# A change to a kernel

A Trainium2 kernel in raw Bass. Each change is traced through the code before it is run; then its result is given, and at the end why.

## The inputs

From the reference program:

~~~python
kernel_name = 'mk_adaln_d1_jaxref_r4_69b49a'
~~~

The reference program's inputs, by name, type and shape:

~~~text
L0_attn_out: float32 [4, 2048, 256]
L0_attn_Ww: float32 [256, 256]
L0_attn_Wr: float32 [256, 256]
L0_attn_decay: float32 [4]
L0_attn_log_alpha: float32 [4]
L0_ffn_w1_w: float32 [1024, 256]
L0_ffn_w1_s: float32 [1024]
L0_ffn_w2_w: float32 [1024, 256]
L0_ffn_w2_s: float32 [1024]
L0_ffn_h1_w: float32 [1024, 1024]
L0_ffn_h1_s: float32 [1024]
L0_ffn_h2_w: float32 [1024, 1024]
L0_ffn_h2_s: float32 [1024]
L0_ffn_w3_w: float32 [256, 1024]
L0_ffn_w3_s: float32 [256]
L0_c: float32 [4, 256]
L0_wmod: float32 [256, 1536]
~~~

## The kernel

This version passes the check below. Parts that the changes do not touch are left out, as marked.

~~~python
from contextlib import ExitStack
import numpy as np
import concourse.bass as bass
from concourse import mybir
F32 = mybir.dt.float32
F32R = mybir.dt.float32r
I32 = mybir.dt.int32
ACT = mybir.ActivationFunctionType
ALU = mybir.AluOpType
AX = mybir.AxisListType
P = 128
B, T, D = 4, 2048, 256
H, DH, C = 4, 64, 64
HID = 1024
KT = D // P
HK = HID // P
NB = 2
NG = B // NB
NP = NB * (H // 2)
STEPS = (T // P) * NG
TOK = NB * P
LEVELS = 6
HB = C // 2
EPS = 1e-5
# ... lines 25 to 28 left out
BLOCKS = BLK_W3 + HK * KT
SLOT = 8
SLOTS = BLOCKS // SLOT
STAGES = 4
EARLY = 2 * STAGES
CO_ID, CO_EYE = 0, P
CO_MASK = CO_EYE + HB
CO_UP = CO_MASK + LEVELS * C
CO_DIST = CO_UP + C
CO_TURN = CO_DIST + 1
CO_ROW = CO_TURN + P
CO_BLK = CO_ROW + P
CO_E = CO_BLK + 2
CO_N = CO_E + 1
# ... lines 43 to 62 left out
def selectors():
    return np.repeat(np.eye(B, dtype=np.float32), P, axis=1)
def half(k):
    return slice(C * k, C * k + C)
def adaln_block(nc, x, wts, wv, wr, wmod, cT, scales, s3, decay, const, sel, out):
    pow_dram = nc.dram_tensor("decay_powers", (H, P), F32, kind="Internal").ap()
    with ExitStack() as ctx:
        def sb(name, shape, dt=F32, c=ctx):
            return c.enter_context(nc.sbuf_tensor(name, [P] + list(shape), dt))
        def sem(name):
            return ctx.enter_context(nc.semaphore(name))
        def sems(name, n):
            return [sem(f"{name}{i}") for i in range(n)]
        duo = [ctx.enter_context(nc.psum_tensor(f"duo{i}", [P, 2, 512], F32)) for i in range(2)]
        solo = [ctx.enter_context(nc.psum_tensor(f"solo{i}", [P, 512], F32)) for i in range(2)]
        mlp = [ctx.enter_context(nc.psum_tensor(f"mlp{i}", [P, 512], F32)) for i in range(2)]
        w_hi = sb("w_hi", [BLOCKS, P], F32R)
        wv_sb = sb("wv_sb", [KT, D])
        wr_sb = sb("wr_sb", [KT, D])
        con = sb("con", [CO_N])
        scale_sb = sb("scale_sb", [4, HK])
        mods = sb("mods", [B, 4, D])
# ... lines 85 to 89 left out
        head_decay = sb("head_decay", [H // 2, 2, C])
        tail_decay = sb("tail_decay", [H])
        chunk_decay = sb("chunk_decay", [H // 2])
        minus_half = sb("minus_half", [NB * H])
        flag_i = sb("flag_i", [1], I32)
        state = [sb(f"state{g}", [NP, DH]) for g in range(NG)]
        rT = [sb(f"rT{g}", [NP, P + 1]) for g in range(NG)]
        xin = sb("xin", [NB, D])
        x_in = sem("x_in")
        decay_in, const_in, c_in, small_in, wst_in = sem("decay_in"), sem("const_in"), sem("c_in"), sem("small_in"), sems("wst_in", STAGES)
        hi_done, diff_done, row_done, gate_done, spread = sem("hi_done"), sem("diff_done"), sem("row_done"), sem("gate_done"), sems("spread", 2)
        exp_ready, gamma_mid, gamma_ready, pow_ready = sem("exp_ready"), sem("gamma_mid"), sem("gamma_ready"), sem("pow_ready")
        pow_turned, pow_row, pow_out, pow_in, pow_full = sem("pow_turned"), sem("pow_row"), sem("pow_out"), sem("pow_in"), sem("pow_full")
        flag_col, flag_row, flag_max, flag_set = sem("flag_col"), sem("flag_row"), sem("flag_max"), sem("flag_set")
        silu_done, mod_full, mod_spread, col_full = sem("silu_done"), sem("mod_full"), sem("mod_spread"), sem("col_full")
        pool_done = sem("pool_done")
        with ExitStack() as tmp:
            wst = [sb(f"wst{s}", [SLOT * P], F32, tmp) for s in range(STAGES)]
            diff = sb("diff", [SLOT * P], F32, tmp)
            wmod_sb = sb("wmod_sb", [KT, 6 * D], F32, tmp)
            cT_sb = sb("cT_sb", [KT, B], F32, tmp)
            scT = sb("scT", [KT, B], F32, tmp)
            s3_sb = sb("s3_sb", [D], F32, tmp)
            sel_sb = sb("sel_sb", [B, P], F32, tmp)
            row = sb("row", [4, D], F32, tmp)
            sgn = sb("sgn", [2, D], F32, tmp)
            mag = sb("mag", [2, D], F32, tmp)
            NPAIR = H // 2
            dec = sb("dec", [NPAIR + H + NPAIR], F32, tmp)
            gam = sb("gam", [NPAIR + H + NPAIR], F32, tmp)
            edec = sb("edec", [NPAIR + H + NPAIR], F32, tmp)
            powers = sb("powers", [H], F32, tmp)
            pow_row_sb = sb("pow_row_sb", [P], F32, tmp)
            hank = sb("hank", [H, C], F32, tmp)
            slot_diff = sb("slot_diff", [SLOTS], F32, tmp)
            any_diff = sb("any_diff", [1], F32, tmp)
            row_diff = sb("row_diff", [1], F32, tmp)
            DEC_PAIR, DEC_ALL, DEC_ALPHA = slice(0, NPAIR), slice(NPAIR, NPAIR + H), slice(NPAIR + H, NPAIR + H + NPAIR)
            with nc.Block() as block:
                @block.sync
                def _(sp):
                    sp.dma_start(dec[:], decay).then_inc(decay_in, 16)
                    sp.dma_start(con[:], const).then_inc(const_in, 16)
                    sp.dma_start(xin[:], x[0:NB, 0:P, :].rearrange("b p d -> p b d")).then_inc(x_in, 16)
                    for s in range(STAGES):
                        sp.dma_start(wst[s][:], wts[s]).then_inc(wst_in[s], 16)
                    def load_slot(u, s):
                        sp.wait_ge(diff_done, u - STAGES + 1)
                        src = wts[u] if isinstance(u, int) else wts[bass.ds(u, 1)].rearrange("a p n -> (a p) n")
                        sp.dma_start(wst[s][:], src).then_inc(wst_in[s], 16)
                    with sp.Fori(1, SLOTS // STAGES) as i:
                        for s in range(STAGES):
                            load_slot(STAGES * i + s, s)
                    for u in range(SLOTS // STAGES * STAGES, SLOTS):
                        load_slot(u, u % STAGES)
                @block.scalar
                def _(act):
                    for dst, src in ((cT_sb[:], cT), (wmod_sb[:], wmod)):
                        act.dma_start(dst, src).then_inc(c_in, 16)
                    for dst, src in ((s3_sb[0:B], s3), (sel_sb[0:B], sel.rearrange("b (a p) -> b a p", p=P)), (scale_sb[:], scales),
                                     (wv_sb[:], wv), (wr_sb[:], wr)):
                        act.dma_start(dst, src).then_inc(small_in, 16)
                    act.wait_ge(c_in, 2 * 16)
                    act.activation(scT[:], cT_sb[:], ACT.Silu).then_inc(silu_done, 1)
                    act.wait_ge(pow_row, 1)
                    act.dma_start(pow_dram, pow_row_sb[0:H, :]).then_inc(pow_out, 16)
                    act.wait_ge(pow_out, 16)
                    for c in range(2):
                        shifted = bass.AP(pow_dram.tensor, pow_dram.offset, [[1, C], [P, H], [1, C]])
                        act.dma_start(hank[half(c)], shifted).then_inc(pow_in, 16)
                    def high(u, s, i):
                        act.wait_ge(wst_in[s], 16 * i + 16)
                        act.copy(w_hi[:, bass.ds(SLOT * u, SLOT), :], wst[s][:].rearrange("p (b n) -> p b n", n=P)).then_inc(hi_done, 1)
                    def rest():
                        for b in range(B):
                            act.wait_ge(mod_spread, b + 1)
                            act.copy(mods[:, b, 0:2, :], duo[b % 2][:, 0, :].rearrange("p (k d) -> p k d", k=2)).then_inc(spread[0], 1)
                    with act.Fori(0, EARLY // STAGES) as i:
                        for s in range(STAGES):
                            high(STAGES * i + s, s, i)
                    rest()
                    with act.Fori(EARLY // STAGES, SLOTS // STAGES) as i:
                        for s in range(STAGES):
                            high(STAGES * i + s, s, i)
                    for u in range(SLOTS // STAGES * STAGES, SLOTS):
                        high(u, u % STAGES, u // STAGES)
                @block.gpsimd
                def _(pool):
                    pool.wait_ge(decay_in, 16)
                    pool.wait_ge(const_in, 16)
                    pool.tensor_scalar(edec[:, 0:NPAIR + H], dec[:, 0:NPAIR + H], -1.0, None, ALU.mult).then_inc(pool_done, 1)
                    pool.tensor_copy(edec[:, DEC_ALPHA], dec[:, DEC_ALPHA]).then_inc(pool_done, 1)
                    pool.memset(chunk_decay[:], float(C)).then_inc(pool_done, 1)
                    pool.wait_ge(pool_done, 3)
                    pool.tensor_tensor(gam[:], con[:, CO_E:CO_E + 1].to_broadcast([P, 2 * NPAIR + H]), edec[:], ALU.pow).then_inc(exp_ready, 1)
                    pool.wait_ge(gamma_ready, 1)
                    pool.tensor_tensor(powers[:], gam[:, DEC_ALL], con[:, CO_DIST:CO_DIST + 1].to_broadcast([P, H]), ALU.pow).then_inc(pow_ready, 1)
                    pool.tensor_tensor(chunk_decay[:], gam[:, DEC_PAIR], chunk_decay[:], ALU.pow)
                    pool.memset(minus_half[:], -0.5)
                    for g in range(NG):
                        pool.memset(state[g][:], 0.0)
                        pool.memset(rT[g][:], 0.0)
                @block.vector
                def _(dve):
                    dve.wait_ge(exp_ready, 1)
                    dve.tensor_scalar(gam[:, 0:NPAIR + H], gam[:, 0:NPAIR + H], 1.0, None, ALU.add).then_inc(gamma_mid, 1)
                    dve.wait_ge(gamma_mid, 1)
                    dve.reciprocal(gam[:, 0:NPAIR + H], gam[:, 0:NPAIR + H]).then_inc(gamma_ready, 1)
                    dve.wait_ge(pow_turned, 1)
                    dve.tensor_copy(pow_row_sb[0:H, :], solo[1][0:H, 0:P]).then_inc(pow_row, 1)
                    def differs(u, s):
                        dve.wait_ge(hi_done, u + 1)
                        if not isinstance(u, int) or u > 0:
                            dve.wait_ge(diff_done, u)
                        dve.scalar_tensor_tensor(diff[:], wst[s][:], 1.0,
                                                 w_hi[:, bass.ds(SLOT * u, SLOT), :].bitcast(F32).rearrange("p b n -> p (b n)"),
                                                 ALU.mult, ALU.not_equal, accum_out=slot_diff[:, bass.ds(u, 1)]).then_inc(diff_done, 1)
                    def tables():
                        dve.wait_ge(pow_full, 2)
                        near_pow = solo[0][:, 0:H * C].rearrange("p (k n) -> p k n", n=C)
                        for k in range(LEVELS):
                            m = con[:, CO_MASK + k * C:CO_MASK + (k + 1) * C]
                            dve.tensor_tensor(level_mask[:, k].rearrange("p e q n -> p (e q) n"), near_pow, m.unsqueeze(1).to_broadcast([P, H, C]), ALU.mult)
                        up = con[:, CO_UP:CO_UP + C].unsqueeze(1).to_broadcast([P, NPAIR, C])
                        for e in range(2):
                            for b in range(NB):
                                dve.tensor_tensor(intra_mask[:, e, b], near_pow[:, e * NPAIR:(e + 1) * NPAIR, :], up, ALU.mult)
                            dve.tensor_copy(tail_decay[:].rearrange("p (q e) -> p e q", e=2)[:, e, :], near_pow[:, e * NPAIR:(e + 1) * NPAIR, C - 1])
                            for c in range(2):
                                row_pow = solo[1][half(e), e * NPAIR * C:(e + 1) * NPAIR * C].rearrange("p (q n) -> p q n", n=C)
                                dve.tensor_copy(head_decay[half(e), :, c, :], row_pow)
                    def modulation():
                        lo_bank, mid_bank, hi_bank = duo[0][0:B, 0, :], duo[0][0:B, 1, :], duo[1][0:B, 0, :]
                        dve.wait_ge(mod_full, 1)
                        dve.tensor_copy(row[0:B, 0, :], lo_bank[:, 0:D])
                        dve.tensor_scalar(row[0:B, 1, :], lo_bank[:, D:2 * D], 1.0, None, ALU.add)
                        dve.tensor_copy(row[0:B, 2, :], mid_bank[:, 0:D])
                        dve.tensor_copy(row[0:B, 3, :], hi_bank[:, D:2 * D]).then_inc(row_done, 1)
                        g = row[0:B, 2:4, :]
                        dve.wait_ge(row_done, 1)
                        dve.tensor_scalar(sgn[0:B], g, 0.0, 2.0, ALU.is_ge, ALU.mult)
                        dve.scalar_tensor_tensor(mag[0:B], g, -1.0, g, ALU.mult, ALU.max).then_inc(gate_done, 1)
                        dve.wait_ge(gate_done, 1)
                        dve.tensor_scalar(sgn[0:B], sgn[0:B], -1.0, None, ALU.add)
                        dve.tensor_scalar(mag[0:B], mag[0:B], 0.25, None, ALU.max).then_inc(gate_done, 1)
                        dve.wait_ge(gate_done, 2)
                        dve.tensor_tensor(g, mag[0:B], sgn[0:B], ALU.mult).then_inc(gate_done, 1)
                        dve.wait_ge(gate_done, 3)
                        dve.wait_ge(small_in, 5 * 16)
                        dve.tensor_tensor(row[0:B, 3, :], row[0:B, 3, :], s3_sb[0:B, :], ALU.mult).then_inc(gate_done, 1)
                        dve.wait_ge(col_full, 1)
                        for k in range(KT):
                            dve.tensor_copy(sbm[:, k, :], mlp[0][:, B * k:B * k + B])
                            dve.tensor_scalar(cb1[:, k, :], mlp[0][:, B * (KT + k):B * (KT + k + 1)], 1.0, None, ALU.add)
                    def rest():
                        for b in range(B):
                            dve.wait_ge(mod_spread, b + 1)
                            dve.tensor_copy(mods[:, b, 2:4, :], duo[b % 2][:, 1, :].rearrange("p (k d) -> p k d", k=2)).then_inc(spread[1], 1)
                        for h in range(NPAIR):
                            dve.tensor_scalar(wr_sb[:, h, :], wr_sb[:, h, :], gam[:, NPAIR + H + h:NPAIR + H + h + 1], None, ALU.mult)
                    modulation()
                    for u in range(STAGES):
                        differs(u, u)
                    tables()
                    with dve.Fori(1, EARLY // STAGES) as i:
                        for s in range(STAGES):
                            differs(STAGES * i + s, s)
                    rest()
                    with dve.Fori(EARLY // STAGES, SLOTS // STAGES) as i:
                        for s in range(STAGES):
                            differs(STAGES * i + s, s)
                    for u in range(SLOTS // STAGES * STAGES, SLOTS):
                        differs(u, u % STAGES)
                    dve.wait_ge(diff_done, SLOTS)
                    dve.tensor_reduce(any_diff[:], slot_diff[:], AX.X, ALU.max).then_inc(flag_col, 1)
                    dve.wait_ge(flag_row, 1)
                    dve.tensor_reduce(row_diff[0:1, :], mlp[1][0:1, 0:P], AX.X, ALU.max).then_inc(flag_max, 1)
                    dve.wait_ge(flag_max, 1)
                    dve.tensor_scalar(flag_i[0:1, :], row_diff[0:1, :], 0.0, None, ALU.is_gt).then_inc(flag_set, 1)
                @block.tensor
                def _(pe):
                    pe.wait_ge(pow_ready, 1)
                    pe.transpose(solo[1][0:H, 0:P], powers[:], con[:, CO_ID:CO_ID + P]).then_inc(pow_turned, 1)
                    pe.wait_ge(silu_done, 1)
                    for i, bank in enumerate((duo[0][0:B, 0, :], duo[0][0:B, 1, :], duo[1][0:B, 0, :])):
                        for k in range(KT):
                            mm = pe.matmul(bank, scT[:, k, :], wmod_sb[:, k, 2 * D * i:2 * D * (i + 1)], start=k == 0, stop=k == KT - 1)
                    mm.then_inc(mod_full, 1)
                    for q in range(2 * KT):
                        for k in range(KT):
                            mm = pe.matmul(mlp[0][:, B * q:B * q + B], wmod_sb[:, k, 3 * D + q * P:3 * D + (q + 1) * P],
                                           scT[:, k, :], start=k == 0, stop=k == KT - 1)
                    mm.then_inc(col_full, 1)
                    pe.wait_ge(pow_in, 32)
                    flat = hank[:].rearrange("p h n -> p (h n)")
                    pe.matmul(solo[0][:, 0:H * C], con[:, CO_TURN:CO_TURN + P], flat, start=True, stop=True).then_inc(pow_full, 1)
                    pe.matmul(solo[1][:, 0:H * C], con[:, CO_ROW:CO_ROW + P], flat, start=True, stop=True).then_inc(pow_full, 1)
                    pe.wait_ge(gate_done, 4)
                    for b in range(B):
                        if b >= 2:
                            for i in range(2):
                                pe.wait_ge(spread[i], b - 1)
                        for i in range(2):
                            mm = pe.matmul(duo[b % 2][:, i, :], sel_sb[0:B, b, :], row[0:B, 2 * i:2 * i + 2, :].rearrange("p k d -> p (k d)"),
                                           start=True, stop=True)
                        mm.then_inc(mod_spread, 1)
                    pe.wait_ge(flag_col, 1)
                    pe.transpose(mlp[1][0:1, 0:P], any_diff[:], con[:, CO_ID:CO_ID + P]).then_inc(flag_row, 1)
        main(nc, ctx, sb, sem, sems, locals())
def main(nc, ctx, sb, sem, sems, env):
    (x, wts, out, duo, solo, mlp, w_hi, wv_sb, wr_sb, con, scale_sb, ca1, sa, ga, gbs, cb1, sbm, level_mask, intra_mask,
     head_decay, tail_decay, chunk_decay, minus_half, flag_i, state, rT, xin, x_in, const_in) = (env[k] for k in (
        "x", "wts", "out", "duo", "solo", "mlp", "w_hi", "wv_sb", "wr_sb", "con", "scale_sb", "ca1", "sa", "ga", "gbs", "cb1", "sbm",
        "level_mask", "intra_mask", "head_decay", "tail_decay", "chunk_decay", "minus_half", "flag_i", "state", "rT",
        "xin", "x_in", "const_in"))
    ident = con[:, CO_ID:CO_ID + P]
    st1 = sb("st1", [NB, 6])
    mv1 = sb("mv1", [NB, 2])
    ve1 = sb("ve1", [NB])
    rstd1 = sb("rstd1", [NB])
    h = sb("h", [NB, D])
# ... lines 311 to 338 left out
    xh = sb("xh", [KT, TOK], F32R)
    xl = sb("xl", [KT, TOK], F32R)
    gate = [sb(f"gate{i}", [TOK]) for i in range(2)]
    full = [sb(f"full{i}", [TOK]) for i in range(2)]
    y = sb("y", [NB, D])
    w_full = sb("w_full", [SLOT, P])
    act_hi = [sb(f"act_hi{i}", [HK, TOK], F32R) for i in range(2)]
    act_lo = [sb(f"act_lo{i}", [HK, TOK], F32R) for i in range(2)]
    ln1_stats, ln1_mv, ln1_ve, ln1_rstd = sem("ln1_stats"), sem("ln1_mv"), sem("ln1_ve"), sem("ln1_rstd")
    h_mid, h_ready, sq_ready, ss_ready = sem("h_mid"), sem("h_ready"), sem("sq_ready"), sem("ss_ready")
    ss_floor, rinv_ready, r_ready, gah_ready, base_ready = (sem(k) for k in (
        "ss_floor", "rinv_ready", "r_ready", "gah_ready", "base_ready"))
    hT_full, hT_ready, rT_full, rT_carry, rT_ready = (sem(k) for k in ("hT_full", "hT_ready", "rT_full", "rT_carry", "rT_ready"))
    v_full, v_ready, kg_full, kg_ready = sem("v_full"), sem("v_ready"), sem("kg_full"), sem("kg_ready")
# ... lines 353 to 368 left out
    layers = [(name, m) for name in ("l1", "l2", "l3") for m in range(HK)]
# ... lines 370 to 377 left out
    def put_after(item, *new):
        at = mixed.index(item) + 1
        mixed[at:at] = new
    put_after(("l1", 1), ("turn", 0))
    put_after(("upd", 1), ("keys", 0))
    put_after(("upd", 2), ("intra", 0))
    for k in range(1, LEVELS - 1):
        put_after(("upd", k), ("turn", k))
    next_norm = {("turn", 2): "stats", ("turn", 3): "norm", ("turn", 4): "unit"}
    def walk(part, now_on, pre=None):
        has_att, has_mlp, has_y, has_next = now_on
        for name, k in mixed:
            if name == "y":
                if has_y:
                    part(name, k)
            elif name in ("l1", "l2", "l3", "ln2"):
                if has_mlp:
                    part(name, k)
            elif has_att:
                part(name, k)
            if has_next and pre and (name, k) in next_norm:
                pre(next_norm[name, k])
    ALL = (True, True, True, True)
    def run(eng, step):
        step(0, 0, 0, (True, False, False, True))
        step(1, 1, 0, (True, True, False, True))
        step(2, 0, 1, ALL)
        with eng.Fori(2, STEPS // 2) as i:
            step(2 * i - 1, 1, i - 1, ALL)
            step(2 * i, 0, i, ALL)
        step(STEPS - 1, 1, STEPS // 2 - 1, (True, True, True, False))
        step(STEPS, 0, STEPS // 2, (False, True, True, False))
        step(STEPS + 1, 1, STEPS // 2, (False, False, True, False))
    def after(eng, semaphore, value):
        if not isinstance(value, int) or value > 0:
            eng.wait_ge(semaphore, value)
    def tokens(dram, g, t):
        rows = slice(t * P, (t + 1) * P) if isinstance(t, int) else bass.ds(t * P, P)
        return dram[g * NB:(g + 1) * NB, rows, :].rearrange("b p d -> p b d")
    def pairs(ap):
        return ap.rearrange("p (q n) -> p q n", q=NP)
    def grams(e):
        return duo[1][:, e, 0:NP * (C + 1)].rearrange("p (q n) -> p q n", n=C + 1)
    def nth(n, k):
        return HK * n - (HK - 1 - k)
    blocks = [(q, c, e) for q in range(NP) for c, e in ((0, 0), (1, 1), (0, 1), (1, 0))]
    tiles = [(q, e, c) for e in range(2) for q in range(NP) for c in range(2)]
    def of_head(ap):
        return ap.rearrange("p (k n) -> p k n", n=HB)
    pair_of = [(b, hp) for b in range(NB) for hp in range(H // 2)]
    UNITS = 3 * HK + 2 * NB
    unit = {key: u for u, key in enumerate(layers)} | {("y", b): 3 * HK + 2 * b for b in range(NB)}
    def units_done(m, u):
        return UNITS * m - (UNITS - 1 - u)
    with nc.Block() as block:
        @block.sync
        def _(sp):
            def load(parts):
                for dst, blk, count in parts:
                    sp.dma_start(w_full[:, dst:dst + count, :],
                                 wts[blk // SLOT].rearrange("p (b n) -> p b n", n=P)[:, blk % SLOT:blk % SLOT + count, :]).then_inc(w_in, 32 // len(parts))
            def load_layers(m):
                for k in range(HK):
                    if k == 0:
                        after(sp, y_full[NB - 1], m - 1)
                    else:
                        sp.wait_ge(l_full[0], nth(m, k - 1))
                    load([(KT * i, w + KT * k, KT) for i, w in enumerate((BLK_W1, BLK_W2))])
                for i, w in ((1, BLK_H1), (2, BLK_H2)):
                    for k in range(HK):
                        if k == 0:
                            sp.wait_ge(l_full[i - 1], nth(m, HK - 1))
                        else:
                            sp.wait_ge(l_full[i], nth(m, k - 1))
                        load([(0, w + HK * k, HK)])
            def load_last(m):
                for k in range(NB):
                    if k == 0:
                        sp.wait_ge(l_full[2], nth(m, HK - 1))
                    else:
                        sp.wait_ge(y_full[k - 1], m)
                    load([(0, BLK_W3, SLOT)])
                    sp.wait_ge(y_half[k], m)
                    load([(0, BLK_W3 + SLOT, SLOT)])
            def program(general):
                run(sp, lambda *args: step(general, *args))
            def step(general, n, g, t, now_on):
                has_att, has_mlp, has_y, has_next = now_on
                if has_next:
                    sp.wait_ge(base_ready, n + 1)
                    sp.dma_start(xin[:], tokens(x, 1 - g, t + g)).then_inc(x_in, 16)
                if has_y:
                    if general:
                        load_last(n - 1)
                    sp.wait_ge(y_ready, n - 1)
                    sp.dma_start(tokens(out, g, t - 1), y[:]).then_inc(y_out, 16)
                if has_mlp and general:
                    load_layers(n)
            any_low = sp.value_load(flag_i[0:1, 0:1], min_val=0, max_val=1)
            with sp.If(any_low > 0):
                program(True)
            with sp.Else():
                program(False)
            sp.wait_ge(y_out, 16 * STEPS)
        @block.gpsimd
        def _(pool):
            def rsqrt(dst, src, done):
                pool.tensor_tensor(dst[:], src[:], minus_half[:, 0:src.shape[1]], ALU.pow).then_inc(done, 1)
            def pre(name, nxt):
                if name == "stats":
                    pool.wait_ge(ln1_ve, nxt)
                    rsqrt(rstd1, ve1, ln1_rstd)
                if name == "norm":
                    pool.wait_ge(ss_floor, nxt)
                    rsqrt(rinv, ssm, rinv_ready)
            def residual(g, nxt, now):
                pool.wait_ge(h_ready, nxt)
                pool.tensor_tensor(gah[:], h[:], ga[:, g * NB:(g + 1) * NB, :], ALU.mult).then_inc(gah_ready, 1)
                pool.wait_ge(gah_ready, nxt)
                if now is not None:
                    pool.wait_ge(x1_ready, now)
                pool.tensor_tensor(base[:], xin[:], gah[:], ALU.add).then_inc(base_ready, 1)
            def step(n, g, t, now_on):
                now, has_next = n + 1, now_on[3]
                def part(name, k):
                    if name == "start":
                        pool.wait_ge(rT_ready, now)
                        pool.tensor_tensor(rg[:].rearrange("p (b q) n -> p b q n", b=NB),
                                           rT[g][:, :, 1:P + 1].rearrange("p (b q) n -> p b q n", b=NB),
                                           head_decay[:].rearrange("p q c n -> p q (c n)").unsqueeze(1).to_broadcast([P, NB, H // 2, P]),
                                           ALU.mult).then_inc(rg_ready, 1)
                    if name == "gram" or (name == "mi" and k < LEVELS - 1):
                        level = k + 1
                        if level == 1:
                            pool.wait_ge(gram_ready, now)
                        if level >= 3:
                            pool.wait_ge(mi_full[level - 2], now)
                        pool.tensor_tensor(lv[level % 2][:].rearrange("p e (b q) n -> p e b (q n)", b=NB),
                                           gram[:].rearrange("p e (b q) n -> p e b (q n)", b=NB),
                                           level_mask[:, level].rearrange("p e q n -> p e (q n)").unsqueeze(2).to_broadcast([P, 2, NB, P]),
                                           ALU.mult).then_inc(lv_ready[level], 1)
                    if name == "attn_out":
                        pool.wait_ge(ln2_ve, now)
                        rsqrt(rstd2, ve2, ln2_rstd)
                        if has_next:
                            residual(1 - g, n + 2, now)
                walk(part, now_on, lambda name: pre(name, n + 2))
            pre("stats", 1)
            pre("norm", 1)
            residual(0, 1, None)
            run(pool, step)
        @block.scalar
        def _(act):
            def step(n, g, t, now_on):
                now = n + 1
                def part(name, k):
                    if name == "start":
                        act.wait_ge(hT_full, now)
                        act.copy(hT[:].rearrange("p k b n -> p (k b n)"), duo[0][:, 0, :]).then_inc(hT_ready, 1)
                    if name == "values":
                        act.wait_ge(v_full, now)
                        act.copy(v[:].rearrange("p b n -> p (b n)"), solo[0][:]).then_inc(v_ready, 1)
                    if name == "gram":
                        act.wait_ge(gram_full, now)
# ... lines 542 to 544 left out
                    if name == "mi":
                        act.wait_ge(mi_full[k], now)
                        act.copy(mi[:].rearrange("p k n -> p (k n)"), duo[0][:, 0, 0:2 * NP * HB]).then_inc(mi_ready[k], 1)
                    if name == "turn":
                        act.wait_ge(inv_t_ready[k], now)
# ... lines 550 to 574 left out
                    if name == "l1":
# ... lines 576 to 580 left out
                        for j in ([k - 1] if k > 0 else []) + ([k] if k == HK - 1 else []):
                            act.wait_ge(prod_ready, nth(n, j))
                            act.copy(act_hi[0][:, j, :], full[j % 2][:]).then_inc(l1_hi, 1)
                    if name in ("l2", "l3"):
                        layer = 1 if name == "l2" else 2
                        act.wait_ge(l_full[layer], nth(n, k))
                        if k >= 2:
                            act.wait_ge(l_ready[layer], nth(n, k - 2))
                        else:
                            act.wait_ge(l_ready[layer - 1], nth(n, HK - 2 + k))
                        s = scale_sb[:, layer + 1, k:k + 1]
                        act.activation(full[k % 2][:], mlp[k % 2][:, 0:TOK], ACT.Gelu, scale=s)
                        act.activation(act_hi[layer % 2][:, k, :], mlp[k % 2][:, 0:TOK], ACT.Gelu, scale=s).then_inc(l_act[layer], 1)
                walk(part, now_on)
            run(act, step)
        @block.vector
        def _(dve):
            def norm_stats(src, st, mv, ve, count, stats_done, mv_done, ve_done):
                for b in range(NB):
                    ins = dve.bn_stats(st[:, b, :], src[:, b, :])
                ins.then_inc(stats_done, 1)
                dve.wait_ge(const_in, 16)
                dve.wait_ge(stats_done, count)
                for b in range(NB):
                    ins = dve.bn_aggr(mv[:, b, :], st[:, b, :])
                ins.then_inc(mv_done, 1)
                dve.wait_ge(mv_done, count)
                dve.tensor_scalar(ve[:], mv[:, :, 1], EPS, None, ALU.add).then_inc(ve_done, 1)
            def pre(name, g, nxt):
                if name == "stats":
                    dve.wait_ge(x_in, 16 * nxt)
                    norm_stats(xin, st1, mv1, ve1, nxt, ln1_stats, ln1_mv, ln1_ve)
                if name == "norm":
                    dve.wait_ge(ln1_rstd, nxt)
                    after(dve, base_ready, nxt - 1)
                    for b in range(NB):
                        ins = dve.scalar_tensor_tensor(h[:, b, :], xin[:, b, :], mv1[:, b, 0:1], ca1[:, g * NB + b, :], ALU.subtract, ALU.mult)
                    ins.then_inc(h_mid, 1)
                    dve.wait_ge(h_mid, nxt)
                    for b in range(NB):
                        ins = dve.scalar_tensor_tensor(h[:, b, :], h[:, b, :], rstd1[:, b:b + 1], sa[:, g * NB + b, :], ALU.mult, ALU.add)
                    ins.then_inc(h_ready, 1)
                    dve.wait_ge(h_ready, nxt)
                    dve.tensor_tensor(r[:], h[:], h[:], ALU.mult).then_inc(sq_ready, 1)
                    dve.wait_ge(sq_ready, nxt)
                    dve.tensor_reduce(ss[:], r[:].rearrange("p b (h d) -> p (b h) d", h=H), AX.X, ALU.add).then_inc(ss_ready, 1)
                    dve.wait_ge(ss_ready, nxt)
                    dve.tensor_scalar(ssm[:], ss[:], 1e-24, None, ALU.max).then_inc(ss_floor, 1)
                if name == "unit":
                    dve.wait_ge(rinv_ready, nxt)
                    dve.tensor_tensor(r[:].rearrange("p b (h d) -> p (b h) d", h=H), h[:].rearrange("p b (h d) -> p (b h) d", h=H),
                                      rinv[:].unsqueeze(2).to_broadcast([P, NB * H, DH]), ALU.mult).then_inc(r_ready, 1)
            def step(n, g, t, now_on):
                now = n + 1
                def low_part(layer, k):
                    dve.tensor_tensor(act_lo[layer % 2][:, k, :], full[k % 2][:], act_hi[layer % 2][:, k, :].bitcast(F32),
                                      ALU.subtract).then_inc(l_ready[layer], 1)
                def part(name, k):
# ... lines 639 to 706 left out
                    if name == "l1":
# ... lines 708 to 710 left out
                        up, s = mlp[k % 2][:, TOK:2 * TOK], scale_sb[:, 1, k:k + 1]
                        dve.scalar_tensor_tensor(full[k % 2][:], up, s, gate[k % 2][:], ALU.mult, ALU.mult).then_inc(prod_ready, 1)
                        for j in ([k - 1] if k > 0 else []) + ([k] if k == HK - 1 else []):
                            dve.wait_ge(l1_hi, nth(n, j))
# ... lines 715 to 719 left out
                    if name == "y":
                        m = n - 1
                        dve.wait_ge(y_full[k], m)
                        if k == 0:
                            after(dve, y_out, 16 * (m - 1))
                        dve.tensor_tensor(y[:, k, :], mlp[k][:, 0:D], gbs[:, g * NB + k, :], ALU.mult).then_inc(y_mid[k], 1)
                        dve.wait_ge(y_mid[k], m)
                        ins = dve.tensor_tensor(y[:, k, :], y[:, k, :], x1[g][:, k, :], ALU.add)
                        if k == NB - 1:
                            ins.then_inc(y_ready, 1)
                walk(part, now_on, lambda name: pre(name, 1 - g, n + 2))
            for name in ("stats", "norm", "unit"):
                pre(name, 0, 1)
            run(dve, step)
        @block.tensor
        def _(pe):
            def program(general):
                run(pe, lambda *args: step(general, *args))
            def step(general, n, g, t, now_on):
                now = n + 1
                def weights_in(m, u):
                    pe.wait_ge(w_in, 32 * units_done(m, u))
                def product(dst, w, parts, is_first, is_last):
                    for i, part in enumerate(parts):
                        general_ops = (w[1], part.bitcast(F32)) if general else (w[0], part)
                        mm = pe.matmul(dst, *general_ops, start=is_first and i == 0, stop=is_last and i == 1)
                    return mm
# ... lines 747 to 901 left out
                        pe.wait_ge(xn2_ready, n)
                        for kt in range(KT):
                            for b in range(NB):
                                mm = pe.transpose(solo[1][:, (kt * NB + b) * P:(kt * NB + b + 1) * P], xn2[:, b, kt * P:(kt + 1) * P], ident)
                        mm.then_inc(h2T_full, 1)
                walk(part, now_on)
            any_low = pe.value_load(flag_i[0:1, 0:1], min_val=0, max_val=1)
            with pe.If(any_low > 0):
                program(True)
            with pe.Else():
                program(False)
INPUTS = ("x", "wts", "wv", "wr", "wmod", "cT", "scales", "s3", "decay", "const", "sel")
def kernel(**inputs):
# ... lines 915 to 917 left out
    def turned(w):
        o, i = w.shape
        return w.reshape(o // P, P, i // P, P).transpose(3, 0, 2, 1).reshape(P, -1, P)
# ... lines 921 to 940 left out
    aps = [nc.dram_tensor(f"in_{k}", arrays[k].shape, F32, kind="ExternalInput").ap() for k in INPUTS]
    out = nc.dram_tensor("out_y", (B, T, D), F32, kind="ExternalOutput").ap()
# ... lines 943 to 946 left out
~~~

## The check

Each version is built for the chip and then run in the instruction-level simulator with its race detector on. The run must end, and the outputs must be finite and agree with the reference within bounds. A version can fail by a data race, a semaphore race, a deadlock, NaN or inf, wrong values, a read of memory that it has not written, or a refusal by the build. The simulator fills memory that was never written with NaN and refuses most reads of bytes that still belong to an earlier tile.

## Change 1, to the kernel above

~~~diff
--- before.py
+++ after.py
@@ -95,6 +95,14 @@
         state = [sb(f"state{g}", [NP, DH]) for g in range(NG)]
         rT = [sb(f"rT{g}", [NP, P + 1]) for g in range(NG)]
         xin = sb("xin", [NB, D])
+        with ExitStack() as early:
+            wst = [sb(f"wst{s}", [SLOT * P], F32, early) for s in range(STAGES)]
+            diff = sb("diff", [SLOT * P], F32, early)
+        act_hi = [sb(f"act_hi{i}", [HK, TOK], F32R) for i in range(2)]
+        act_lo = [sb(f"act_lo{i}", [HK, TOK], F32R) for i in range(2)]
+        slot_diff = sb("slot_diff", [SLOTS])
+        any_diff = sb("any_diff", [1])
+        row_diff = sb("row_diff", [1])
         x_in = sem("x_in")
         decay_in, const_in, c_in, small_in, wst_in = sem("decay_in"), sem("const_in"), sem("c_in"), sem("small_in"), sems("wst_in", STAGES)
         hi_done, diff_done, row_done, gate_done, spread = sem("hi_done"), sem("diff_done"), sem("row_done"), sem("gate_done"), sems("spread", 2)
@@ -103,9 +111,21 @@
         flag_col, flag_row, flag_max, flag_set = sem("flag_col"), sem("flag_row"), sem("flag_max"), sem("flag_set")
         silu_done, mod_full, mod_spread, col_full = sem("silu_done"), sem("mod_full"), sem("mod_spread"), sem("col_full")
         pool_done = sem("pool_done")
+        def load_slot(sp, u):
+            if u >= STAGES:
+                sp.wait_ge(diff_done, u - STAGES + 1)
+            sp.dma_start(wst[u % STAGES][:], wts[u]).then_inc(wst_in[u % STAGES], 16)
+        def high_part(act, u):
+            act.wait_ge(wst_in[u % STAGES], 16 * (u // STAGES + 1))
+            act.copy(w_hi[:, SLOT * u:SLOT * (u + 1), :], wst[u % STAGES][:].rearrange("p (b n) -> p b n", n=P)).then_inc(hi_done, 1)
+        def differs(dve, u):
+            dve.wait_ge(hi_done, u + 1)
+            if u > 0:
+                dve.wait_ge(diff_done, u)
+            dve.scalar_tensor_tensor(diff[:], wst[u % STAGES][:], 1.0,
+                                     w_hi[:, SLOT * u:SLOT * (u + 1), :].bitcast(F32).rearrange("p b n -> p (b n)"),
+                                     ALU.mult, ALU.not_equal, accum_out=slot_diff[:, u:u + 1]).then_inc(diff_done, 1)
         with ExitStack() as tmp:
-            wst = [sb(f"wst{s}", [SLOT * P], F32, tmp) for s in range(STAGES)]
-            diff = sb("diff", [SLOT * P], F32, tmp)
             wmod_sb = sb("wmod_sb", [KT, 6 * D], F32, tmp)
             cT_sb = sb("cT_sb", [KT, B], F32, tmp)
             scT = sb("scT", [KT, B], F32, tmp)
@@ -121,9 +141,6 @@
             powers = sb("powers", [H], F32, tmp)
             pow_row_sb = sb("pow_row_sb", [P], F32, tmp)
             hank = sb("hank", [H, C], F32, tmp)
-            slot_diff = sb("slot_diff", [SLOTS], F32, tmp)
-            any_diff = sb("any_diff", [1], F32, tmp)
-            row_diff = sb("row_diff", [1], F32, tmp)
             DEC_PAIR, DEC_ALL, DEC_ALPHA = slice(0, NPAIR), slice(NPAIR, NPAIR + H), slice(NPAIR + H, NPAIR + H + NPAIR)
             with nc.Block() as block:
                 @block.sync
@@ -131,17 +148,18 @@
                     sp.dma_start(dec[:], decay).then_inc(decay_in, 16)
                     sp.dma_start(con[:], const).then_inc(const_in, 16)
                     sp.dma_start(xin[:], x[0:NB, 0:P, :].rearrange("b p d -> p b d")).then_inc(x_in, 16)
-                    for s in range(STAGES):
+                    sp.dma_start(wst[0][:], wts[0]).then_inc(wst_in[0], 16)
+                    sp.wait_ge(pow_row, 1)
+                    sp.dma_start(pow_dram, pow_row_sb[0:H, :]).then_inc(pow_out, 16)
+                    sp.dma_start(wst[1][:], wts[1]).then_inc(wst_in[1], 16)
+                    sp.wait_ge(pow_out, 16)
+                    for c in range(2):
+                        shifted = bass.AP(pow_dram.tensor, pow_dram.offset, [[1, C], [P, H], [1, C]])
+                        sp.dma_start(hank[half(c)], shifted).then_inc(pow_in, 16)
+                    for s in range(2, STAGES):
                         sp.dma_start(wst[s][:], wts[s]).then_inc(wst_in[s], 16)
-                    def load_slot(u, s):
-                        sp.wait_ge(diff_done, u - STAGES + 1)
-                        src = wts[u] if isinstance(u, int) else wts[bass.ds(u, 1)].rearrange("a p n -> (a p) n")
-                        sp.dma_start(wst[s][:], src).then_inc(wst_in[s], 16)
-                    with sp.Fori(1, SLOTS // STAGES) as i:
-                        for s in range(STAGES):
-                            load_slot(STAGES * i + s, s)
-                    for u in range(SLOTS // STAGES * STAGES, SLOTS):
-                        load_slot(u, u % STAGES)
+                    for u in range(STAGES, EARLY + STAGES):
+                        load_slot(sp, u)
                 @block.scalar
                 def _(act):
                     for dst, src in ((cT_sb[:], cT), (wmod_sb[:], wmod)):
@@ -151,28 +169,12 @@
                         act.dma_start(dst, src).then_inc(small_in, 16)
                     act.wait_ge(c_in, 2 * 16)
                     act.activation(scT[:], cT_sb[:], ACT.Silu).then_inc(silu_done, 1)
-                    act.wait_ge(pow_row, 1)
-                    act.dma_start(pow_dram, pow_row_sb[0:H, :]).then_inc(pow_out, 16)
-                    act.wait_ge(pow_out, 16)
-                    for c in range(2):
-                        shifted = bass.AP(pow_dram.tensor, pow_dram.offset, [[1, C], [P, H], [1, C]])
-                        act.dma_start(hank[half(c)], shifted).then_inc(pow_in, 16)
-                    def high(u, s, i):
-                        act.wait_ge(wst_in[s], 16 * i + 16)
-                        act.copy(w_hi[:, bass.ds(SLOT * u, SLOT), :], wst[s][:].rearrange("p (b n) -> p b n", n=P)).then_inc(hi_done, 1)
-                    def rest():
-                        for b in range(B):
-                            act.wait_ge(mod_spread, b + 1)
-                            act.copy(mods[:, b, 0:2, :], duo[b % 2][:, 0, :].rearrange("p (k d) -> p k d", k=2)).then_inc(spread[0], 1)
-                    with act.Fori(0, EARLY // STAGES) as i:
-                        for s in range(STAGES):
-                            high(STAGES * i + s, s, i)
-                    rest()
-                    with act.Fori(EARLY // STAGES, SLOTS // STAGES) as i:
-                        for s in range(STAGES):
-                            high(STAGES * i + s, s, i)
-                    for u in range(SLOTS // STAGES * STAGES, SLOTS):
-                        high(u, u % STAGES, u // STAGES)
+                    for u in range(EARLY // 2):
+                        high_part(act, u)
+                    for b in range(B):
+                        act.wait_ge(mod_spread, b + 1)
+                        act.copy(mods[:, b, 0:2, :], duo[b % 2][:, 0, :].rearrange("p (k d) -> p k d", k=2)).then_inc(spread[0], 1)
+                        high_part(act, EARLY // 2 + b)
                 @block.gpsimd
                 def _(pool):
                     pool.wait_ge(decay_in, 16)
@@ -197,13 +199,6 @@
                     dve.reciprocal(gam[:, 0:NPAIR + H], gam[:, 0:NPAIR + H]).then_inc(gamma_ready, 1)
                     dve.wait_ge(pow_turned, 1)
                     dve.tensor_copy(pow_row_sb[0:H, :], solo[1][0:H, 0:P]).then_inc(pow_row, 1)
-                    def differs(u, s):
-                        dve.wait_ge(hi_done, u + 1)
-                        if not isinstance(u, int) or u > 0:
-                            dve.wait_ge(diff_done, u)
-                        dve.scalar_tensor_tensor(diff[:], wst[s][:], 1.0,
-                                                 w_hi[:, bass.ds(SLOT * u, SLOT), :].bitcast(F32).rearrange("p b n -> p (b n)"),
-                                                 ALU.mult, ALU.not_equal, accum_out=slot_diff[:, bass.ds(u, 1)]).then_inc(diff_done, 1)
                     def tables():
                         dve.wait_ge(pow_full, 2)
                         near_pow = solo[0][:, 0:H * C].rearrange("p (k n) -> p k n", n=C)
@@ -241,31 +236,18 @@
                         for k in range(KT):
                             dve.tensor_copy(sbm[:, k, :], mlp[0][:, B * k:B * k + B])
                             dve.tensor_scalar(cb1[:, k, :], mlp[0][:, B * (KT + k):B * (KT + k + 1)], 1.0, None, ALU.add)
-                    def rest():
-                        for b in range(B):
-                            dve.wait_ge(mod_spread, b + 1)
-                            dve.tensor_copy(mods[:, b, 2:4, :], duo[b % 2][:, 1, :].rearrange("p (k d) -> p k d", k=2)).then_inc(spread[1], 1)
-                        for h in range(NPAIR):
-                            dve.tensor_scalar(wr_sb[:, h, :], wr_sb[:, h, :], gam[:, NPAIR + H + h:NPAIR + H + h + 1], None, ALU.mult)
+                    for u in range(2):
+                        differs(dve, u)
                     modulation()
-                    for u in range(STAGES):
-                        differs(u, u)
+                    for u in range(2, EARLY // 2):
+                        differs(dve, u)
                     tables()
-                    with dve.Fori(1, EARLY // STAGES) as i:
-                        for s in range(STAGES):
-                            differs(STAGES * i + s, s)
-                    rest()
-                    with dve.Fori(EARLY // STAGES, SLOTS // STAGES) as i:
-                        for s in range(STAGES):
-                            differs(STAGES * i + s, s)
-                    for u in range(SLOTS // STAGES * STAGES, SLOTS):
-                        differs(u, u % STAGES)
-                    dve.wait_ge(diff_done, SLOTS)
-                    dve.tensor_reduce(any_diff[:], slot_diff[:], AX.X, ALU.max).then_inc(flag_col, 1)
-                    dve.wait_ge(flag_row, 1)
-                    dve.tensor_reduce(row_diff[0:1, :], mlp[1][0:1, 0:P], AX.X, ALU.max).then_inc(flag_max, 1)
-                    dve.wait_ge(flag_max, 1)
-                    dve.tensor_scalar(flag_i[0:1, :], row_diff[0:1, :], 0.0, None, ALU.is_gt).then_inc(flag_set, 1)
+                    for b in range(B):
+                        dve.wait_ge(mod_spread, b + 1)
+                        dve.tensor_copy(mods[:, b, 2:4, :], duo[b % 2][:, 1, :].rearrange("p (k d) -> p k d", k=2)).then_inc(spread[1], 1)
+                        differs(dve, EARLY // 2 + b)
+                    for h in range(NPAIR):
+                        dve.tensor_scalar(wr_sb[:, h, :], wr_sb[:, h, :], gam[:, NPAIR + H + h:NPAIR + H + h + 1], None, ALU.mult)
                 @block.tensor
                 def _(pe):
                     pe.wait_ge(pow_ready, 1)
@@ -293,15 +275,15 @@
                             mm = pe.matmul(duo[b % 2][:, i, :], sel_sb[0:B, b, :], row[0:B, 2 * i:2 * i + 2, :].rearrange("p k d -> p (k d)"),
                                            start=True, stop=True)
                         mm.then_inc(mod_spread, 1)
-                    pe.wait_ge(flag_col, 1)
-                    pe.transpose(mlp[1][0:1, 0:P], any_diff[:], con[:, CO_ID:CO_ID + P]).then_inc(flag_row, 1)
         main(nc, ctx, sb, sem, sems, locals())
 def main(nc, ctx, sb, sem, sems, env):
     (x, wts, out, duo, solo, mlp, w_hi, wv_sb, wr_sb, con, scale_sb, ca1, sa, ga, gbs, cb1, sbm, level_mask, intra_mask,
-     head_decay, tail_decay, chunk_decay, minus_half, flag_i, state, rT, xin, x_in, const_in) = (env[k] for k in (
+     head_decay, tail_decay, chunk_decay, minus_half, flag_i, state, rT, xin, act_hi, act_lo, slot_diff, any_diff, row_diff) = (env[k] for k in (
         "x", "wts", "out", "duo", "solo", "mlp", "w_hi", "wv_sb", "wr_sb", "con", "scale_sb", "ca1", "sa", "ga", "gbs", "cb1", "sbm",
         "level_mask", "intra_mask", "head_decay", "tail_decay", "chunk_decay", "minus_half", "flag_i", "state", "rT",
-        "xin", "x_in", "const_in"))
+        "xin", "act_hi", "act_lo", "slot_diff", "any_diff", "row_diff"))
+    x_in, const_in, diff_done, flag_col, flag_row, flag_max, flag_set, load_slot, high_part, differs = (env[k] for k in (
+        "x_in", "const_in", "diff_done", "flag_col", "flag_row", "flag_max", "flag_set", "load_slot", "high_part", "differs"))
     ident = con[:, CO_ID:CO_ID + P]
     st1 = sb("st1", [NB, 6])
     mv1 = sb("mv1", [NB, 2])
@@ -342,8 +324,6 @@
     full = [sb(f"full{i}", [TOK]) for i in range(2)]
     y = sb("y", [NB, D])
     w_full = sb("w_full", [SLOT, P])
-    act_hi = [sb(f"act_hi{i}", [HK, TOK], F32R) for i in range(2)]
-    act_lo = [sb(f"act_lo{i}", [HK, TOK], F32R) for i in range(2)]
     ln1_stats, ln1_mv, ln1_ve, ln1_rstd = sem("ln1_stats"), sem("ln1_mv"), sem("ln1_ve"), sem("ln1_rstd")
     h_mid, h_ready, sq_ready, ss_ready = sem("h_mid"), sem("h_ready"), sem("sq_ready"), sem("ss_ready")
     ss_floor, rinv_ready, r_ready, gah_ready, base_ready = (sem(k) for k in (
@@ -384,22 +364,26 @@
     for k in range(1, LEVELS - 1):
         put_after(("upd", k), ("turn", k))
     next_norm = {("turn", 2): "stats", ("turn", 3): "norm", ("turn", 4): "unit"}
-    def walk(part, now_on, pre=None):
+    def walk(part, now_on, pre=None, split=None):
         has_att, has_mlp, has_y, has_next = now_on
         for name, k in mixed:
             if name == "y":
                 if has_y:
                     part(name, k)
             elif name in ("l1", "l2", "l3", "ln2"):
+                slot = EARLY + layers.index((name, k)) if name != "ln2" else SLOTS
                 if has_mlp:
                     part(name, k)
+                elif has_att and split and slot < SLOTS:
+                    split(slot)
             elif has_att:
                 part(name, k)
             if has_next and pre and (name, k) in next_norm:
                 pre(next_norm[name, k])
     ALL = (True, True, True, True)
+    def first_step(step):
+        step(0, 0, 0, (True, False, False, True))
     def run(eng, step):
-        step(0, 0, 0, (True, False, False, True))
         step(1, 1, 0, (True, True, False, True))
         step(2, 0, 1, ALL)
         with eng.Fori(2, STEPS // 2) as i:
@@ -473,6 +457,11 @@
                     sp.dma_start(tokens(out, g, t - 1), y[:]).then_inc(y_out, 16)
                 if has_mlp and general:
                     load_layers(n)
+            sp.wait_ge(base_ready, 1)
+            sp.dma_start(xin[:], tokens(x, 1, 0)).then_inc(x_in, 16)
+            for u in range(EARLY + STAGES, SLOTS):
+                load_slot(sp, u)
+            sp.wait_ge(flag_set, 1)
             any_low = sp.value_load(flag_i[0:1, 0:1], min_val=0, max_val=1)
             with sp.If(any_low > 0):
                 program(True)
@@ -525,6 +514,7 @@
             pre("stats", 1)
             pre("norm", 1)
             residual(0, 1, None)
+            first_step(step)
             run(pool, step)
         @block.scalar
         def _(act):
@@ -591,7 +581,8 @@
                         s = scale_sb[:, layer + 1, k:k + 1]
                         act.activation(full[k % 2][:], mlp[k % 2][:, 0:TOK], ACT.Gelu, scale=s)
                         act.activation(act_hi[layer % 2][:, k, :], mlp[k % 2][:, 0:TOK], ACT.Gelu, scale=s).then_inc(l_act[layer], 1)
-                walk(part, now_on)
+                walk(part, now_on, split=lambda slot: high_part(act, slot))
+            first_step(step)
             run(act, step)
         @block.vector
         def _(dve):
@@ -727,9 +718,16 @@
                         ins = dve.tensor_tensor(y[:, k, :], y[:, k, :], x1[g][:, k, :], ALU.add)
                         if k == NB - 1:
                             ins.then_inc(y_ready, 1)
-                walk(part, now_on, lambda name: pre(name, 1 - g, n + 2))
+                walk(part, now_on, lambda name: pre(name, 1 - g, n + 2), lambda slot: differs(dve, slot))
             for name in ("stats", "norm", "unit"):
                 pre(name, 0, 1)
+            first_step(step)
+            dve.wait_ge(diff_done, SLOTS)
+            dve.tensor_reduce(any_diff[:], slot_diff[:], AX.X, ALU.max).then_inc(flag_col, 1)
+            dve.wait_ge(flag_row, 1)
+            dve.tensor_reduce(row_diff[0:1, :], mlp[1][0:1, 0:P], AX.X, ALU.max).then_inc(flag_max, 1)
+            dve.wait_ge(flag_max, 1)
+            dve.tensor_scalar(flag_i[0:1, :], row_diff[0:1, :], 0.0, None, ALU.is_ge).then_inc(flag_set, 1)
             run(dve, step)
         @block.tensor
         def _(pe):
@@ -905,6 +903,10 @@
                                 mm = pe.transpose(solo[1][:, (kt * NB + b) * P:(kt * NB + b + 1) * P], xn2[:, b, kt * P:(kt + 1) * P], ident)
                         mm.then_inc(h2T_full, 1)
                 walk(part, now_on)
+            first_step(lambda *args: step(False, *args))
+            pe.wait_ge(flag_col, 1)
+            pe.transpose(mlp[1][0:1, 0:P], any_diff[:], ident).then_inc(flag_row, 1)
+            pe.wait_ge(flag_set, 1)
             any_low = pe.value_load(flag_i[0:1, 0:1], min_val=0, max_val=1)
             with pe.If(any_low > 0):
                 program(True)
~~~

### Trace

1. The hunks in order.
   - Setup buffers: `wst` (4 × 4096 B) and `diff` (4096 B) go into an `early` stack that closes at once. `act_hi`, `act_lo` (4 × 8192 B) are allocated next; `slot_diff`, `any_diff`, `row_diff` become permanent.
   - Helpers `load_slot`, `high_part`, `differs` are lifted out, using `wst_in`, `hi_done`, `diff_done`.
   - Sync: the `pow_dram` write and `hank` reads move here; slots 0 to 11 are loaded here.
   - Scalar: slots 0 to 7 are copied, 4 to 7 between the `mods` copies.
   - Vector: slots 0 to 7 are compared around `modulation()` and `tables()`; the flag code leaves.
   - Tensor: the flag transpose leaves.
   - `main`: new env names; `walk` gets `split`; step 0 becomes `first_step`; sync loads the remaining slots; the flag is computed after step 0 with `is_ge` in place of `is_gt`; sync and tensor wait on `flag_set`.

2. Overlay. `act_hi` and `act_lo` cover 32768 B from the place where `early` began, and `wst` with `diff` cover the first 20480 B. So `act_hi[0]` lies on `wst[0..1]`, `act_hi[1]` on `wst[2..3]`, `act_lo[0]` on `diff` and beyond. The `tmp` buffers and those of `main` come after the live 32 KiB, so slot DMAs crossing the block boundary touch none of them. Growth of the permanent set is only the small flag columns.

3. Does an activation land on a slot still being read? The first write is `act.copy(act_hi[0][:, j, :], ...)` in step 1, after `act.wait_ge(prod_ready, nth(n, j))`. The vector engine increments `prod_ready` only after `dve.wait_ge(diff_done, SLOTS)`. That covers every comparison, each after its `hi_done`, each of those after its full `wst_in`. `act_lo` is written by the vector engine itself after the same wait. The reuse is ordered by completion counts.

4. Counts in the first block. `EARLY` is 8. Sync loads u = 4..11, waiting `diff_done` 1..8; the vector engine compares 0,1, then 2,3, then 4..7, which gives exactly 8. Slot 4 goes to `wst[0]`, and `high_part` waits 32; slot 8 is waited for with 48 in `main`. A slot's next load needs the previous comparison, so two loads never share one count in flight. `diff` is rewritten only after `diff_done` u.

5. Is there a cycle in the first block? Sync holds slot 1 until `pow_row`, which comes from the vector copy placed before `differs(0)`. The chain behind it is `decay_in`, `exp_ready`, `gamma_ready`, `pow_ready`, `pow_turned`; none needs slot 1. `differs(1)` then needs `wst_in[1]`, already issued before the `pow_out` wait. Slots 2 and 3 need only `pow_out`. At b = 0 both copies wait `mod_spread` 1, which needs `gate_done` 4 from `modulation()`; that runs before `differs(2)`. At b = 2 the tensor engine waits `spread` 1 on both, incremented before the interleaved slot 4. `hank` is read after `pow_in` 32. This closes.

6. Removed waits. Scalar loses `pow_row` and `pow_out`; sync carries both for the same DMAs, and the second DMA reads DRAM only after `pow_out` reaches 16. Tensor's `flag_col` and `flag_set` waits reappear in `main`. The value loads once relied on the block boundary and now follow `wait_ge(flag_set, 1)`.

7. Slot coverage in step 0. The constants of the `BLK_` offsets are left out; the loads in `load_layers` and `load_last` suggest 16+16+64+64+16 = 176 blocks, 22 slots. `split` offers 8 + 0..23, cut at `SLOTS`: l1 gives 8..15, l2 gives 16..21. `split` fires only for attention without MLP, so only at n = 0; n = 32 and 33 have no attention. The order of `mixed` is left out, but scalar and vector walk the same list.

8. Does sync starve step 0? It issues `tokens(x, 1, 0)` after `base_ready` 1, as the old step 0 did (1-g = 1, t+g = 0), before `load_slot(sp, 12)`, which waits `diff_done` 9. So the `x_in` 32 wait inside step 0 is fed. Slot 21 waits 18. Sync then stops at `flag_set`; its next job, in step 1, needs `base_ready` 2, which the pool gives in step 0. The tensor engine waits `flag_col` only after issuing its whole step 0. No cycle appears.

9. `w_hi` and bank `mlp[1]`. Step 1's tensor reads of `w_hi` follow `flag_set`, behind all `hi_done`. The flag transpose writes `mlp[1]`; the reduce reads it, `flag_max` then `flag_set` follow, and step 1 writes come later. Whether step 0 attention uses `mlp[1]` is in left-out part lines.

10. `is_ge`. `slot_diff` holds counts of unequal elements, so `row_diff` is at least 0 and the flag is always 1. Is that a wrong value? It selects `program(True)`, the full-precision branch: `w[1], part.bitcast(F32)` with weights from `wts`. This is valid for any weights, merely slower; 1 lies within `max_val=1`. Step 0 has no MLP, so passing `False` there is harmless.

11. The general branch's counts. One m has 8+8+8 layer loads plus 4 last loads, equal to `UNITS` = 28, each adding 32. First trip: m=1, u=0 waits 32·1; m=1, u=27 waits 32·28; m=2, u=0 waits 32·29. Sync issues `load_last(1)` before `load_layers(2)` in step 2. Reuse of `w_full` waits `l_full[0]` ≥ 1 for k=1, `l_full[0]` ≥ 8 before l2, `y_half` between halves, and `y_full[1]` ≥ m-1 before the next layers. In the last trip, n=33, only `load_last(32)` remains. The counts agree; the tensor-side layer and y lines are left out.

12. Names. `main` unpacks `act_hi`, `act_lo`, the three flag buffers, `x_in`, `const_in` and all helpers from `locals()`; the closures carry `wst`, `diff`, `wst_in`, `hi_done`. Transposing `any_diff` with `ident` uses the same slice of `con` as before.

13. Weighing. No fault is found in the printed lines. The riskiest new access is the `act_hi` write over `wst`, closed by `dve.wait_ge(diff_done, SLOTS)` ahead of `prod_ready`. The remaining risk is the forced general branch, partly unseen, and the handles used after `early` closes. The forecast is a pass, with the slower branch always taken.

Verdict before the run: it passes the check (chance of passing: 80 in 100).

### Result

The version passed the check.

## Why change 1 passed

A near version read memory that it had not written, or went out of bounds:

~~~text
RuntimeError: Attempt to read data for sbuf tensor wst0 (id: 26) accessed memory that's potentially conflicting with
  - act_hi0 (line 71, 
~~~

From that version to this one:

~~~diff
--- before.py
+++ after.py
@@ -375,5 +375,5 @@
                 if has_mlp:
                     part(name, k)
-                elif split and slot < SLOTS:
+                elif has_att and split and slot < SLOTS:
                     split(slot)
             elif has_att:
@@ -728,5 +728,5 @@
             dve.tensor_reduce(row_diff[0:1, :], mlp[1][0:1, 0:P], AX.X, ALU.max).then_inc(flag_max, 1)
             dve.wait_ge(flag_max, 1)
-            dve.tensor_scalar(flag_i[0:1, :], row_diff[0:1, :], 0.0, None, ALU.is_gt).then_inc(flag_set, 1)
+            dve.tensor_scalar(flag_i[0:1, :], row_diff[0:1, :], 0.0, None, ALU.is_ge).then_inc(flag_set, 1)
             run(dve, step)
         @block.tensor
~~~

The place most easily broken is the overlay. `wst` and `diff` leave the `early` stack before `act_hi` and `act_lo` are allocated, so `act_hi[0]` (8192 B) covers `wst[0]` and `wst[1]` (4096 B each). The code is sound only if every staging read comes before the first activation write.

Two lines ensure this. `elif has_att and split and slot < SLOTS:` limits the split calls to step 0, the one step with attention and no MLP. `dve.wait_ge(diff_done, SLOTS)` then holds the vector engine, and with it `prod_ready` and the `act_hi[0]` copies of step 1, until all comparisons are done.

The near version had `elif split and slot < SLOTS:`. The last call, `step(STEPS + 1, ...)` with `(False, False, True, False)`, is n = 33 and has no MLP either. There the walk called `split` again from slot 8, and 8 % `STAGES` is 0, so `high_part` and `differs` addressed `wst0` after the activations had overwritten it. The waits do not stop this, since `wst_in` and `hi_done` already stand high enough. The message names a read of `wst0` conflicting with `act_hi0`; it does not name the instruction, so the slot 8 read at n = 33 is the likely one. The deciding rule, that most reads of bytes another tensor has taken over are refused, comes from the stated check and the message.

On a chip. No chip run of this version is shown, and a pass in the simulator leaves that open.

The trace in hindsight. The forecast was right. Step 7 decided it: `split` "fires only for attention without MLP, so only at n = 0". Step 3 supplied the other half, the order of the first `act_hi` write after `diff_done`.

Step 6 is false in "Tensor's `flag_col` and `flag_set` waits reappear": the removed tensor code waited on `flag_col` only, and its `flag_set` wait is new.

Step 13 ranks the activation write as the riskiest access; the near version broke on the opposite side, a staging read after that write, which step 7 had already closed. The pass settles, for the checker, step 13's doubt about handles used after `early` closes and the unseen parts of the general branch.

Steps 7, 9 and 11 rested on left-out lines, among them the inferred total of 22 slots.

To carry over. When staging buffers share bytes with later buffers and their reads are hooked into a shared step routine, evaluate the hook's condition for every step's flags, the draining steps at the end included, and confirm that no staging read can run after the first overwrite.
